# A change to a kernel

A Trainium2 kernel in Tile for eight cores. Each change is traced through the code before it is run; then its result is given, and at the end why.

## The inputs

From the reference program:

~~~python
kernel_name = 'mk_prb_d1_jaxref_r4_65530d'
_drawn_inputs = setup_float32
def setup_float32(seed: int=0):
    np.random.seed(seed)
    _w = jnp.asarray
    def _L0_attn_setup():
        import jax, jax.numpy as jnp
        import numpy as np
        B, S, D_MODEL, N_HEADS = (2, 512, 512, 16)
        HEAD_DIM = D_MODEL // N_HEADS
        ROPE_BASE = 10000.0
        def _rope_cos_sin(seq_len, head_dim, dtype):
            inv_freq = 1.0 / ROPE_BASE ** (jnp.arange(0, head_dim, 2, dtype=jnp.float32) / head_dim)
            t = jnp.arange(seq_len, dtype=jnp.float32)
            freqs = jnp.outer(t, inv_freq)
            emb = jnp.concatenate([freqs, freqs], axis=-1)
            return (jnp.cos(emb).astype(dtype), jnp.sin(emb).astype(dtype))
        def _rotate_half(x):
            half = x.shape[-1] // 2
            return jnp.concatenate([-x[..., half:], x[..., :half]], axis=-1)
        def _apply_rope(q, k):
            cos, sin = _rope_cos_sin(q.shape[2], q.shape[3], q.dtype)
            cos = cos[None, None]
            sin = sin[None, None]
            q = q * cos + _rotate_half(q) * sin
            k = k * cos + _rotate_half(k) * sin
            return (q, k)
        key = jax.random.key(0)
        kx, kq, kk, kv, ko = jax.random.split(key, 5)
        s = 1.0 / np.sqrt(D_MODEL)
        return {'x': jax.random.normal(kx, (B, S, D_MODEL), dtype=jnp.float32), 'Wq': jax.random.normal(kq, (D_MODEL, D_MODEL), dtype=jnp.float32) * s, 'Wk': jax.random.normal(kk, (D_MODEL, D_MODEL), dtype=jnp.float32) * s, 'Wv': jax.random.normal(kv, (D_MODEL, D_MODEL), dtype=jnp.float32) * s, 'Wo': jax.random.normal(ko, (D_MODEL, D_MODEL), dtype=jnp.float32) * s}
    _L0_attn_in = _L0_attn_setup()
    def _L0_ffn_setup():
        import jax, jax.numpy as jnp
        import numpy as np
        NUM_EXPERTS_PER_TOK = 2
        key = jax.random.key(0)
        k1, k2, k3, k4 = jax.random.split(key, 4)
        B, S, D, O, E = (4, 512, 512, 512, 8)
        x = jax.random.normal(k1, (B, S, D), dtype=jnp.float32)
        gate_w = jax.random.normal(k2, (E, D), dtype=jnp.float32) * (1.0 / np.sqrt(D))
        expert_w = jax.random.normal(k3, (E, O, D), dtype=jnp.float32) * (1.0 / np.sqrt(D))
        expert_b = jax.random.normal(k4, (E, O), dtype=jnp.float32) * 0.01
        return {'x': x, 'gate_w': gate_w, 'expert_w': expert_w, 'expert_b': expert_b}
    _L0_ffn_in = _L0_ffn_setup()
    _d = {'L0_attn_x': _L0_attn_in['x'], 'L0_attn_Wq': _L0_attn_in['Wq'], 'L0_attn_Wk': _L0_attn_in['Wk'], 'L0_attn_Wv': _L0_attn_in['Wv'], 'L0_attn_Wo': _L0_attn_in['Wo'], 'L0_ffn_gate_w': _L0_ffn_in['gate_w'], 'L0_ffn_expert_w': _L0_ffn_in['expert_w'], 'L0_ffn_expert_b': _L0_ffn_in['expert_b']}
    _x0 = _d['L0_attn_x']
    _d['L0_attn_x'] = jax.random.normal(jax.random.fold_in(jax.random.key(0), 1), (8, 512, 512), dtype=_x0.dtype)
    del _x0
    return _d
def setup_float32(seed=0):
    import zlib
    import numpy as np
    out = dict(_drawn_inputs(seed))
    spreads = {}
    factors = {'L0_ffn_expert_b': 8.0}
    for name, (base, spread) in spreads.items():
        noise = np.random.default_rng([zlib.crc32(name.encode()), seed]).standard_normal(out[name].shape)
        drawn = base * np.exp(spread * noise) if base else spread * noise
        out[name] = jnp.asarray(drawn.astype(out[name].dtype))
    for name, factor in factors.items():
        out[name] = (out[name] * factor).astype(out[name].dtype)
    return out
def setup_inputs():
    return {k: jnp.asarray(v).astype(jnp.bfloat16) for k, v in setup_float32(0).items()}
~~~

## The kernel

This version passes the check below.

~~~python
import numpy as np
from concourse import bass, mybir
from concourse.libnrt import (
    PhysicalAddress,
    get_dma_mask_from_physical,
    logical_to_physical_core_id,
)
DT = mybir.dt
BF = DT.bfloat16
FH = DT.float16
F32 = DT.float32
I32 = DT.int32
U16 = DT.uint16
AF = mybir.ActivationFunctionType
ALU = mybir.AluOpType
ET = mybir.EngineType
AX = mybir.AxisListType
S, D, H, HD, E = 512, 512, 16, 32, 8
C = 64
NT = S // 128
def input_shard_spec():
    return {"L0_attn_x": (("core_a", "core_b", "hbm"), None, None)}
def _rope_tables():
    import ml_dtypes
    inv = 1.0 / 10000.0 ** (np.arange(0, HD, 2, dtype=np.float32) / HD)
    fr = np.outer(np.arange(S, dtype=np.float32), inv)
    emb = np.concatenate([fr, fr], axis=-1).T
    t = np.concatenate([np.tile(np.cos(emb), (4, 1)), np.tile(np.sin(emb), (4, 1))], axis=1)
    return t.astype(ml_dtypes.bfloat16)
def _mats():
    import ml_dtypes
    perm = np.zeros((128, 128), np.float32)
    for q in range(4):
        for o in range(32):
            if o < 16:
                perm[32 * q + o + 16, 32 * q + o] = -1.0
            else:
                perm[32 * q + o - 16, 32 * q + o] = 1.0
    before = np.triu(np.ones((128, 128), np.float32), 1)
    ones = np.ones((128, 128), np.float32)
    return np.concatenate([perm, before, ones], axis=1).astype(ml_dtypes.bfloat16)
def _consts():
    import ml_dtypes
    io8 = np.tile(np.arange(E, dtype=np.float32), (128, 1))
    io64 = np.tile(np.arange(1, C + 1, dtype=np.float32), (128, 1))
    t = np.concatenate([_rope_tables().astype(np.float32), io8, io64], axis=1)
    return t.astype(ml_dtypes.bfloat16)
def _sel():
    import ml_dtypes
    return np.repeat(np.eye(E, dtype=np.float32), 128, axis=1).astype(ml_dtypes.bfloat16)
def kernel(tc, ins, outs):
    nc = tc.nc
    x_d = ins["L0_attn_x"]
    out = outs[0]
    v, sc, g, pe = nc.vector, nc.scalar, nc.gpsimd, nc.tensor
    d_mats = nc.inline_tensor(_mats())
    d_cst = nc.inline_tensor(_consts())
    d_sel = nc.inline_tensor(_sel())
    keys_np = np.concatenate([np.tile(np.arange(S), (128, 1)), np.arange(128)[:, None] + 128 * np.arange(NT)[None, :]], axis=1)
    d_keys = nc.inline_tensor(keys_np.astype(np.float32))
    scale = 1.0 / float(np.sqrt(np.float32(HD)))
    with (
        tc.sbuf_pool(name="sb", bufs=1) as sb,
        tc.sbuf_pool(name="wk", bufs=2) as wk,
        tc.sbuf_pool(name="pTp", bufs=5) as pTp,
        tc.sbuf_pool(name="sw", bufs=1) as sw,
        tc.sbuf_pool(name="rq", bufs=4) as rq,
        tc.sbuf_pool(name="rp", bufs=5) as rp,
        tc.psum_pool(name="pss", bufs=2) as pss,
        tc.psum_pool(name="psm", bufs=2) as psm,
        tc.psum_pool(name="pso", bufs=2) as pso,
    ):
        every = sb.tile([128, E, NT, D], BF, name="every")
        x = sb.tile([128, NT, D], BF, name="x")
        xr = x_d[0].rearrange("(t p) d -> p t d", p=128)
        mats = sb.tile([128, 384], BF, name="mats")
        cst = sb.tile([128, 2 * S + E + C], BF, name="cst")
        sel = sb.tile([8, E, 128], BF, name="sel")
        gw = sb.tile([8, D], BF, name="gw")
        eb = sb.tile([8, D], BF, name="eb")
        wT = {}
        xT = sb.tile([128, 4, S], BF, name="xT")
        def load(k, src):
            wT[k] = sb.tile([128, 4, 512], BF, name="w" + str(k))
            nc.sync.dma_start_transpose(out=wT[k][:], in_=src)
        sc.preload_act_table_set("natural_log_exp_and_others")
        nc.sync.dma_start(out=x[:, 0:1], in_=xr[:, 0:1])
        nc.scalar.dma_start(out=x[:, 1:2], in_=xr[:, 1:2])
        nc.sync.dma_start(out=x[:, 2:3], in_=xr[:, 2:3])
        nc.scalar.dma_start(out=x[:, 3:4], in_=xr[:, 3:4])
        nc.scalar.dma_start(out=mats[:], in_=d_mats[:, :])
        load("Wq", ins["L0_attn_Wq"][:, :])
        load("Wk", ins["L0_attn_Wk"][:, :])
        nc.sync.dma_start(out=cst[:], in_=d_cst[:, :])
        nc.sync.dma_start(out=gw[:], in_=ins["L0_ffn_gate_w"][:, :])
        nc.sync.dma_start_transpose(out=xT[:], in_=x_d[0])
        load("Wv", ins["L0_attn_Wv"][:, :])
        nc.sync.dma_start(out=eb[:], in_=ins["L0_ffn_expert_b"][:, :])
        nc.sync.dma_start(out=sel[:].rearrange("p e m -> p (e m)"), in_=d_sel[:, :])
        for e in range(E):
            load(e, ins["L0_ffn_expert_w"][e])
            if e == 4:
                load("Wo", ins["L0_attn_Wo"][:, :])
        cos, sin = cst[:, 0:512], cst[:, 512:1024]
        io8 = cst[:, 2 * S : 2 * S + E]
        io64 = cst[:, 2 * S + E :]
        perm, before, ones = (mats[:, 128 * k : 128 * k + 128] for k in range(3))
        warm = sb.tile([128, 512], BF, name="warm")
        v.memset(warm[:].bitcast(F32), 0.0)
        pw = pso.tile([128, S], F32, name="pw", tag="o")
        for k in range(8):
            pe.matmul(pw[:], lhsT=warm[:, 0:128], rhs=warm[:], start=True, stop=True)
        ident = sb.tile([128, 128], BF, name="ident")
        idn = ident[:]
        g.memset(idn, 1.0)
        g.affine_select(
            out=idn, in_=idn, pattern=[[-1, 128]], compare_op=ALU.is_equal, fill=0.0, base=0, channel_multiplier=1
        )
        for t in range(NT):
            g.memset(every[:, 1:, t].bitcast(F32), 0.0)
        eps = sb.tile([128, 1], F32, name="eps")
        v.memset(eps[:], 1e-5)
        onef = sb.tile([128, 128], F32, name="onef")
        g.memset(onef[:], 1.0)
        xnT = sb.tile([128, 4, S], BF, name="xnT")
        xn = sb.tile([128, NT, D], BF, name="xn")
        st = sb.tile([128, NT, 6], F32, name="st")
        mv = sb.tile([128, NT, 2], F32, name="mv")
        rs = sb.tile([128, NT], F32, name="rs")
        nm = sb.tile([128, NT], F32, name="nm")
        def stats(t):
            v.bn_stats(st[:, t, :], x[:, t, :])
            v.bn_aggr(mv[:, t, :], st[:, t, :])
            sc.activation(rs[:, t : t + 1], mv[:, t, 1:2], AF.Ln, bias=eps[:])
            sc.activation(rs[:, t : t + 1], rs[:, t : t + 1], AF.Exp, scale=-0.5)
        def normalise(t):
            v.tensor_scalar(xn[:, t, :], x[:, t, :], mv[:, t, 0:1], rs[:, t : t + 1], op0=ALU.subtract, op1=ALU.mult)
            tp = psm.tile([128, 4, 128], BF, name="tp", tag="m")
            for d in range(4):
                pe.transpose(tp[:, d, :], xn[:, t, d * 128 : d * 128 + 128], idn)
            sc.activation(xnT[:, :, t * 128 : t * 128 + 128], tp[:], AF.Copy)
        gT = sb.tile([128, 4, 8], BF, name="gT")
        shp = [128, NT, E]
        L = sb.tile([128, NT, E], F32, name="L")
        top = sb.tile([128, NT, 8], F32, name="top")
        ti = sb.tile([128, NT, 8], U16, name="ti")
        w12 = sb.tile([128, 2, NT], F32, name="w12")
        e2 = sb.tile([128, NT], F32, name="e2")
        gs = sb.tile([128, E], F32, name="gs")
        wg = sb.tile([128, NT, E], BF, name="wg")
        oh = sb.tile([128, 2, NT, E], F32, name="oh")
        wgT = sb.tile([8, S], BF, name="wgT")
        mk = sb.tile([128, NT, E], BF, name="mk")
        slot = sb.tile([128, NT, E], F32, name="slot")
        one = [sb.tile([128, E, C], BF, name="one%d" % i) for i in range(NT)]
        onew = [sb.tile([128, E, C], BF, name="onew%d" % i) for i in range(NT)]
        Xs = [sb.tile([128, 4, E, 2 * C], BF, name="Xs%d" % p) for p in range(2)]
        ys = [sb.tile([128, E, D], BF, name="ys%d" % p) for p in range(2)]
        bk = [sb.tile([128, E, 128], BF, name="bk%d" % p) for p in range(2)]
        def gate_weights():
            tg = psm.tile([128, 4, 8], BF, name="tg", tag="m")
            for d in range(4):
                pe.transpose(tg[:, d, :], gw[:, d * 128 : d * 128 + 128], idn[0:8, 0:8])
            v.tensor_copy(gT[:], tg[:])
        def gate():
            pl = psm.tile([128, NT + 1, E], F32, name="pl", tag="m")
            for d in range(4):
                pe.matmul(pl[:, NT, :], lhsT=ones, rhs=gT[:, d, :], start=d == 0, stop=d == 3)
            for t in range(NT):
                for d in range(4):
                    pe.matmul(pl[:, t, :], lhsT=xT[:, d, t * 128 : t * 128 + 128], rhs=gT[:, d, :], start=d == 0, stop=d == 3)
            v.tensor_copy(gs[:], pl[:, NT, :])
            v.tensor_tensor(L[:], gs[:, None, :].to_broadcast(shp), nm[:, :, None].to_broadcast(shp), op=ALU.mult)
            v.tensor_tensor(L[:], L[:], pl[:, 0:NT, :], op=ALU.add)
            for t in range(NT):
                v.max(top[:, t, :], L[:, t, :])
            for t in range(NT):
                v.max_index(ti[:, t, :], top[:, t, :], L[:, t, :])
            for k in range(2):
                v.tensor_tensor(oh[:, k], io8[:, None, :].to_broadcast(shp), ti[:, :, k : k + 1].to_broadcast(shp), op=ALU.is_equal)
            v.tensor_tensor(mk[:], oh[:, 0], oh[:, 1], op=ALU.add)
        def place():
            pp = psm.tile([128, NT, E], F32, name="pp", tag="m")
            pe.matmul(pp[:].rearrange("p t e -> p (t e)"), lhsT=before, rhs=mk[:].rearrange("p t e -> p (t e)"), start=True, stop=True)
            v.scalar_tensor_tensor(slot[:], pp[:], 1.0, mk[:], op0=ALU.add, op1=ALU.mult)
        sh = [128, E, C]
        def mark(i):
            v.tensor_tensor(
                one[i][:],
                io64[:, None, :].to_broadcast(sh),
                slot[:, i, :, None].to_broadcast(sh),
                op=ALU.is_equal,
            )
        def differ():
            v.tensor_tensor(e2[:], top[:, :, 1], top[:, :, 0], op=ALU.subtract)
            v.tensor_tensor(e2[:], e2[:], rs[:], op=ALU.mult)
        def weigh():
            sc.activation(e2[:], e2[:], AF.Exp)
            v.tensor_scalar(w12[:, 0], e2[:], 1.0, None, op0=ALU.add)
            v.reciprocal(w12[:, 0], w12[:, 0])
            v.tensor_tensor(w12[:, 1], e2[:], w12[:, 0], op=ALU.mult)
            for k in range(2):
                v.tensor_tensor(oh[:, k], oh[:, k], w12[:, k, :, None].to_broadcast(shp), op=ALU.mult)
            v.tensor_tensor(wg[:], oh[:, 0], oh[:, 1], op=ALU.add)
        def weigh_marks(i):
            g.tensor_tensor(onew[i][:], one[i][:], wg[:, i, :, None].to_broadcast(sh), op=ALU.mult)
        def dispatch(i):
            p, h = i // 2, i % 2
            for dd in range(2):
                pd = pss.tile([128, 2, E * C], F32, name="pd", tag="s")
                for k in range(2):
                    d = 2 * dd + k
                    pe.matmul(
                        pd[:, k, :],
                        lhsT=xn[:, i, d * 128 : d * 128 + 128],
                        rhs=one[i][:].rearrange("p e c -> p (e c)"),
                        start=True,
                        stop=True,
                    )
                src = pd[:].rearrange("p k (e c) -> p k e c", e=E)
                dst = Xs[p][:, 2 * dd : 2 * dd + 2, :, h * C : h * C + C]
                if dd == 0 or i < 2:
                    sc.activation(dst, src, AF.Copy)
                else:
                    v.tensor_copy(dst, src)
        def expert(p, e):
            py = pso.tile([128, D], F32, name="py", tag="o")
            for d in range(4):
                pe.matmul(py[:], lhsT=Xs[p][:, d, e, :], rhs=wT[e][:, d, :], start=d == 0, stop=d == 3)
            if e % 2 == 0:
                sc.activation(ys[p][:, e, :], py[:], AF.Copy)
            else:
                v.tensor_copy(ys[p][:, e, :], py[:])
        def back(p):
            pb = psm.tile([128, E, 128], BF, name="pb", tag="m")
            for e in range(E):
                for h in range(2):
                    pe.transpose(pb[h * C : h * C + C, e, :], onew[2 * p + h][:, e, :], idn, tile_position=(0, h * C))
            sc.activation(bk[p][:], pb[:], AF.Copy)
        def gate_transposed():
            tw = psm.tile([8, S], BF, name="tw", tag="m")
            for t in range(NT):
                pe.transpose(tw[:, t * 128 : t * 128 + 128], wg[:, t, :], idn)
            v.tensor_copy(wgT[:], tw[:])
        qk = sb.tile([128, 4, 2, S], BF, name="qk")
        t12 = {}
        pqs = {}
        def rotations(z, oo):
            for b in range(2):
                pq = pqs[z, oo]
                qs = rq.tile([128, S], BF, name="qs")
                sc.activation(qs[:], pq[b], AF.Copy)
                t1 = rp.tile([128, S], BF, name="t1")
                t2 = rp.tile([128, S], BF, name="t2")
                v.tensor_tensor(t2[:], qs[:], sin, op=ALU.mult)
                g.tensor_tensor(t1[:], qs[:], cos, op=ALU.mult)
                t12[z, 2 * oo + b] = t1, t2
        def q_product():
            for oo in range(2):
                pq = pss.tile([128, 2, S], F32, name="pq", tag="s")
                pqs[0, oo] = [pq[:, 0], pq[:, 1]]
            stats(0)
            stats(1)
            normalise(0)
            for t in range(NT):
                if t + 2 < NT:
                    stats(t + 2)
                if t + 1 < NT:
                    normalise(t + 1)
                ts = slice(t * 128, t * 128 + 128)
                for o in range(4):
                    for d in range(4):
                        pe.matmul(
                            pqs[0, o // 2][o % 2][:, ts],
                            lhsT=wT["Wq"][:, d, o * 128 : o * 128 + 128],
                            rhs=xnT[:, d, ts],
                            start=d == 0,
                            stop=d == 3,
                        )
            v.tensor_scalar(nm[:], mv[:, :, 0], -1.0, None, op0=ALU.mult)
        def k_product(oo):
            if oo:
                pq = pss.tile([128, 2, S], F32, name="pq", tag="s")
                pq = [pq[:, 0], pq[:, 1]]
            else:
                pq = [pso.tile([128, S], F32, name="pq", tag="o")[:] for _ in range(2)]
            for b in range(2):
                for d in range(4):
                    c0 = (2 * oo + b) * 128
                    pe.matmul(pq[b], lhsT=wT["Wk"][:, d, c0 : c0 + 128], rhs=xnT[:, d, :], start=d == 0, stop=d == 3)
            pqs[1, oo] = pq
        def rotate(z, o):
            t1, t2 = t12[z, o]
            pr = pso.tile([128, S], F32, name="pr", tag="o")
            pe.matmul(pr[:], lhsT=perm, rhs=t2[:], start=True, stop=True)
            v.tensor_tensor(qk[:, o, z], pr[:], t1[:], op=ALU.add)
        V = sb.tile([128, NT, H, HD + 1], BF, name="V")
        g.memset(V[:, :, :, HD : HD + 1], 1.0)
        def values(t):
            pv = psm.tile([128, D], F32, name="pv", tag="m")
            for d in range(4):
                pe.matmul(pv[:], lhsT=xnT[:, d, t * 128 : t * 128 + 128], rhs=wT["Wv"][:, d, :], start=d == 0, stop=d == 3)
            sc.activation(V[:, t, :, 0:HD], pv[:].rearrange("p (h d) -> p h d", d=HD), AF.Copy)
        mine = sb.tile([128, NT, D], BF, name="mine")
        sums = sb.tile([128, NT, H], F32, name="sums")
        aTs = sb.tile([128, NT, 4, 128], BF, name="aTs")
        ds = bass.ds
        def transposed(i, at):
            tpa = psm.tile([128, 4, 128], BF, name="tpa", tag="m")
            atf = at[:].rearrange("p h d -> p (h d)")
            for d in range(4):
                pe.transpose(tpa[:, d, :], atf[:, d * 128 : d * 128 + 128], idn)
            v.tensor_copy(aTs[:, ds(i, 1)], tpa[:, None])
        ats, avs, pTs = {}, {}, {}
        def scores(i, q):
            n = (i + 1) * 128
            ps = [pss.tile([128, 2, 512], F32, name="ps", tag="s") for _ in range(2)]
            for j in range(i + 1):
                for r in range(4):
                    p0 = 32 * r
                    pe.matmul(
                        ps[r // 2][:, r % 2, j * 128 : j * 128 + 128],
                        lhsT=qk[p0 : p0 + 32, q, 1, j * 128 : j * 128 + 128],
                        rhs=qk[p0 : p0 + 32, q, 0, i * 128 : i * 128 + 128],
                        start=True,
                        stop=True,
                        tile_position=(p0, 0),
                    )
            for k in range(2):
                pT = pTp.tile([128, 2, 512], BF, name="pT")
                sc.activation(pT[:, :, 0:n], ps[k][:, :, 0:n], AF.Exp, scale=scale)
                g.affine_select(
                    out=pT[:, :, i * 128 : n],
                    in_=pT[:, :, i * 128 : n],
                    pattern=[[0, 2], [1, 128]],
                    compare_op=ALU.is_ge,
                    fill=0.0,
                    base=0,
                    channel_multiplier=-1,
                )
                pTs[i, 2 * q + k] = pT
        def mix(i, hp):
            z, pT = hp // 4, pTs.pop((i, hp))
            if hp == 0:
                ats[i] = wk.tile([128, H, HD], BF, name="at")
            if hp % 4 == 0:
                avs[i, z] = psm.tile([128, 8, HD + 1], F32, name="av", tag="m")
            av, at = avs[i, z], ats[i]
            for hh in range(2):
                h = 2 * hp + hh
                for j in range(i + 1):
                    pe.matmul(
                        av[:, h % 8, :],
                        lhsT=pT[:, hh, j * 128 : j * 128 + 128],
                        rhs=V[:, j, h, :],
                        start=j == 0,
                        stop=j == i,
                    )
            if hp % 4 == 3:
                sm = sums[:, i, 8 * z : 8 * z + 8]
                v.tensor_copy(sm[:, :, None], av[:, :, HD : HD + 1])
                rc = wk.tile([128, 8], F32, name="rc")
                v.reciprocal(rc[:], sm)
                v.tensor_tensor(at[:, 8 * z : 8 * z + 8, :], av[:, :, 0:HD], rc[:, :, None].to_broadcast([128, 8, HD]), op=ALU.mult)
        at_s = sw.tile([128, H, HD], BF, name="at_s")
        keys = sw.tile([128, S + NT], F32, name="keys")
        def safe_heads(i, o):
            for r in range(4):
                p0 = 32 * r
                h = o * 4 + r
                ps = pss.tile([128, 2, 512], F32, name="ps", tag="s")
                qh = sw.tile([32, 1, 128], BF, name="qh")
                kh = sw.tile([32, 1, S], BF, name="kh")
                sc.activation(qh[:], qk[p0 : p0 + 32, ds(o, 1), 0, ds(i * 128, 128)], AF.Copy)
                sc.activation(kh[:], qk[p0 : p0 + 32, ds(o, 1), 1, :], AF.Copy)
                pe.matmul(ps[:, 0, :], lhsT=qh[:, 0, :], rhs=kh[:, 0, :], start=True, stop=True)
                sf = sw.tile([128, 512], F32, name="sf")
                v.tensor_scalar(sf[:], keys[:, 0:S], keys[:, ds(i + S, 1)], -3.0e38, op0=ALU.is_gt, op1=ALU.mult)
                v.scalar_tensor_tensor(sf[:], ps[:, 0, :], scale, sf[:], op0=ALU.mult, op1=ALU.add)
                mx = sw.tile([128, 1], F32, name="mx")
                v.reduce_max(mx[:], sf[:], axis=AX.X)
                v.tensor_scalar(sf[:], sf[:], mx[:], None, op0=ALU.subtract)
                P = sw.tile([128, 512], BF, name="P")
                sc.activation(P[:], sf[:], AF.Exp)
                tpp = psm.tile([128, 4, 128], BF, name="tpp", tag="m")
                for j in range(NT):
                    pe.transpose(tpp[:, j, :], P[:, j * 128 : j * 128 + 128], idn)
                PT = sw.tile([128, 4, 128], BF, name="PT")
                v.tensor_copy(PT[:], tpp[:])
                av = psm.tile([128, 1, HD + 1], F32, name="av", tag="m")
                for j in range(NT):
                    pe.matmul(
                        av[:, 0, :],
                        lhsT=PT[:, j, :],
                        rhs=V[:, j, ds(h, 1), :].rearrange("p a c -> p (a c)"),
                        start=j == 0,
                        stop=j == NT - 1,
                    )
                rc = sw.tile([128, 1], F32, name="rcs")
                v.reciprocal(rc[:], av[:, 0, HD : HD + 1])
                v.tensor_scalar(at_s[:, ds(h, 1), :], av[:, :, 0:HD], rc[:], None, op0=ALU.mult)
        pos = {}
        def combine(i, c0, c1, es=range(E)):
            p, h = i // 2, i % 2
            if es[0] == 0:
                pos[i, c0] = pso.tile([128, D], F32, name="po", tag="o")
            for e in es:
                pe.matmul(
                    pos[i, c0][:, c0:c1],
                    lhsT=bk[p][h * C : h * C + C, e, :],
                    rhs=ys[p][h * C : h * C + C, e, c0:c1],
                    start=e == 0,
                    stop=False,
                    tile_position=(h * C, 0),
                )
        def dense(i):
            po = pso.tile([128, D], F32, name="po", tag="o")
            for e in range(E):
                pb = psm.tile([128, 128], F32, name="pb", tag="m")
                pe.matmul(pb[:], lhsT=sel[:, e, :], rhs=wgT[:, ds(i * 128, 128)], start=True, stop=True)
                wb = sw.tile([128, 128], BF, name="wb")
                sc.activation(wb[:], pb[:], AF.Copy)
                xe = sw.tile([128, 4, 128], BF, name="xe")
                v.tensor_tensor(xe[:], xnT[:, :, ds(i * 128, 128)], wb[:, None, :].to_broadcast([128, 4, 128]), op=ALU.mult)
                for d in range(4):
                    pe.matmul(po[:], lhsT=xe[:, d, :], rhs=wT[e][:, d, :], start=e == 0 and d == 0, stop=False)
            return po
        def complete(i, c0, c1, po=None):
            po = po or pos.pop((i, c0))
            pe.matmul(po[:, c0:c1], lhsT=wgT[:, ds(i * 128, 128)], rhs=eb[:, c0:c1], start=False, stop=False)
            for d in range(4):
                lhsT = aTs[:, ds(i, 1), d, :].rearrange("p a t -> p (a t)")
                pe.matmul(po[:, c0:c1], lhsT=lhsT, rhs=wT["Wo"][:, d, c0:c1], start=False, stop=d == 3)
            v.tensor_tensor(mine[:, ds(i, 1), c0:c1], po[:, None, c0:c1], x[:, ds(i, 1), c0:c1], op=ALU.add)
        def send(k, i, c0, c1):
            recv = cc.sems[k]
            for arm in tc.SwitchCoreId([ET.Pool], n=128):
                r = arm.logical % 8
                base = arm.logical - r
                phys = [logical_to_physical_core_id(base + q, arm.node_id_4) for q in range(8)]
                if r == 0:
                    if k == 0:
                        cc.wait_entry_barrier(synchronizes=[every[:]])
                    inc = sum(bin(get_dma_mask_from_physical(phys[q], phys[0])).count("1") for q in range(1, 8))
                    cc.wait_inc(recv, inc, acquire=[every[:, :, i, c0:c1]])
                else:
                    pa = PhysicalAddress.from_phys(phys[0])
                    cc.remote_dma(
                        every[:, r, i, c0:c1],
                        mine[:, i, c0:c1],
                        remote_sem=recv,
                        pid=pa.pnc,
                        routing_id=pa.rid,
                        dma_engine_mask=get_dma_mask_from_physical(phys[r], phys[0]),
                    )
            o_i = out[:, i * 128 : i * 128 + 128, c0:c1].rearrange("b p d -> p b d")
            nc.sync.dma_start(out=o_i[:, 0], in_=mine[:, i, c0:c1])
            nc.sync.dma_start(out=o_i[:, 1:8], in_=every[:, 1:8, i, c0:c1])
        group = [list(range(8))]
        flag = sb.tile([128, 1], F32, name="flag")
        flags = sb.tile([128, 8, 1], F32, name="flags")
        ri = sb.tile([128, 1], I32, name="ri")
        def check():
            ok = sb.tile([128, NT * H], F32, name="ok")
            oks = sb.tile([128, 1], F32, name="oks")
            sf = sums[:].rearrange("p t h -> p (t h)")
            v.tensor_scalar(ok[:], sf, 1e-25, None, op0=ALU.is_ge)
            v.scalar_tensor_tensor(ok[:], sf, 1e25, ok[:], op0=ALU.is_le, op1=ALU.mult)
            v.reduce_sum(oks[:], ok[:], axis=AX.X)
            most = sb.tile([128, 1], F32, name="most")
            v.reduce_max(most[:], slot[:].rearrange("p t e -> p (t e)"), axis=AX.X)
            v.tensor_scalar(most[:], most[:], float(C), None, op0=ALU.is_le)
            v.tensor_tensor(oks[:], oks[:], most[:], op=ALU.mult)
            pc = psm.tile([128, 1], F32, name="pc", tag="m")
            pe.matmul(pc[:], lhsT=onef[:], rhs=oks[:], start=True, stop=True)
            v.tensor_scalar(flag[:], pc[:], float(128 * NT * H) - 0.5, None, op0=ALU.is_lt)
        cc = None
        with tc.manual_schedule(engines={ET.PE, ET.Pool, ET.DVE, ET.Activation}):
            q_product()
            gate_weights()
            rotations(0, 0)
            rotations(0, 1)
            k_product(0)
            gate()
            k_product(1)
            rotate(0, 0)
            rotate(0, 1)
            place()
            mark(0)
            mark(1)
            rotations(1, 0)
            values(0)
            rotations(1, 1)
            differ()
            values(1)
            dispatch(0)
            weigh()
            rotate(1, 0)
            rotate(1, 1)
            weigh_marks(0)
            weigh_marks(1)
            values(2)
            mark(2)
            dispatch(1)
            mark(3)
            rotate(0, 2)
            rotate(0, 3)
            values(3)
            expert(0, 0)
            dispatch(2)
            expert(0, 1)
            weigh_marks(2)
            weigh_marks(3)
            dispatch(3)
            pairs = [(i, q) for i in range(NT) for q in range(4)]
            fill = [(4, expert, (0, 2)), (1, rotate, (1, 2)), (1, rotate, (1, 3))]
            fill += [(4, expert, (0, e)) for e in range(3, E)]
            fill += [(2, gate_transposed, ()), (2, back, (0,))]
            fill += [(4, expert, (1, e)) for e in range(E)]
            fill += [(2, back, (1,))]
            for e in range(0, E, 2):
                fill += [(1, combine, (0, 0, 512, (e, e + 1))), (1, combine, (1, 0, 512, (e, e + 1)))]
            fill += [(5, complete, (0, 0, 512)), (0, send, (0, 0, 0, 512))]
            fill += [(5, complete, (1, 0, 512)), (0, send, (1, 1, 0, 512))]
            for e in range(0, E, 2):
                fill += [(1, combine, (2, 0, 512, (e, e + 1))), (1, combine, (3, 0, 256, (e, e + 1)))]
            fill += [(5, complete, (2, 0, 512)), (0, send, (2, 2, 0, 512))]
            total = float(sum(f[0] for f in fill))
            done = 0.0
            n = len(pairs)
            def step(u):
                nonlocal done
                if u < n:
                    i, q = pairs[u]
                    scores(i, q)
                while fill and done < total * (u + 1) / (n + 1):
                    c, f, a = fill.pop(0)
                    f(*a)
                    done += c
                if u:
                    i, q = pairs[u - 1]
                    mix(i, 2 * q)
                    mix(i, 2 * q + 1)
                    if q == 1 and i > 0:
                        transposed(i - 1, ats[i - 1])
            for u in range(7):
                step(u)
            g.memset(every[:, 0, 0, 0:2].bitcast(F32), 0.0)
        with (
            tc.collective(replica_groups=group, shared_outs=[every[:], flags[:]], sems=NT + 2) as cc,
            tc.manual_schedule(engines={ET.PE, ET.Pool}),
        ):
            for u in range(7, n + 1):
                step(u)
            for c, f, a in fill:
                f(*a)
            combine(3, 256, 512)
            transposed(3, ats[3])
            complete(3, 0, 256)
            send(3, 3, 0, 256)
            complete(3, 256, 512)
            send(4, 3, 256, 512)
            check()
            cc.remote_dma_broadcast_einops(flags[:], flag[:], remote_sem=cc.sems[NT + 1], repeat="R p f -> S p R f")
            cc.wait_inc(cc.sems[NT + 1], 16, acquire=[flags[:]])
            v.reduce_sum(flag[:], flags[:].rearrange("p r f -> p (r f)"), axis=AX.X)
            v.tensor_copy(ri[:], flag[:])
        rv = nc.values_load(ri[0:1, 0:1], min_val=0, max_val=8)
        with tc.If(rv > 0):
            nc.sync.dma_start(out=keys[:], in_=d_keys[:, :])
            with tc.For_i(0, NT, 1) as i:
                with tc.For_i(0, 4, 1) as o:
                    safe_heads(i, o)
                transposed(i, at_s)
                complete(i, 0, 512, dense(i))
            with tc.collective(replica_groups=group, shared_outs=[every[:]], sems=1) as cc2:
                cc2.remote_dma_broadcast_einops(every[:], mine[:], remote_sem=cc2.sems[0], repeat="R p t d -> S p R t d")
                cc2.wait_inc(cc2.sems[0], 16, acquire=[every[:]])
            nc.sync.dma_start(out=out.rearrange("b (t p) d -> p b t d", p=128), in_=every[:])
~~~

## The check

Each version is built for the chip and then run in the instruction-level simulator with its race detector on. The run must end, and the outputs must be finite and agree with the reference within bounds. A version can fail by a data race, a semaphore race, a deadlock, NaN or inf, wrong values, a read of memory that it has not written, or a refusal by the build. The simulator fills memory that was never written with NaN and refuses most reads of bytes that still belong to an earlier tile. Tile gives a tile its slot at its first write; tiles of one tag take their slots in the order in which the code first writes them, while other ready work may be reordered; a deadlock over slots is found when the kernel is built.

## Change 1, to the kernel above

~~~diff
--- before.py
+++ after.py
@@ -101,6 +101,7 @@
             load(e, ins["L0_ffn_expert_w"][e])
             if e == 4:
                 load("Wo", ins["L0_attn_Wo"][:, :])
+        pid = nc.sync.partition_id()
         cos, sin = cst[:, 0:512], cst[:, 512:1024]
         io8 = cst[:, 2 * S : 2 * S + E]
         io64 = cst[:, 2 * S + E :]
@@ -116,8 +117,6 @@
         g.affine_select(
             out=idn, in_=idn, pattern=[[-1, 128]], compare_op=ALU.is_equal, fill=0.0, base=0, channel_multiplier=1
         )
-        for t in range(NT):
-            g.memset(every[:, 1:, t].bitcast(F32), 0.0)
         eps = sb.tile([128, 1], F32, name="eps")
         v.memset(eps[:], 1e-5)
         onef = sb.tile([128, 128], F32, name="onef")
@@ -432,30 +431,19 @@
                 lhsT = aTs[:, ds(i, 1), d, :].rearrange("p a t -> p (a t)")
                 pe.matmul(po[:, c0:c1], lhsT=lhsT, rhs=wT["Wo"][:, d, c0:c1], start=False, stop=d == 3)
             v.tensor_tensor(mine[:, ds(i, 1), c0:c1], po[:, None, c0:c1], x[:, ds(i, 1), c0:c1], op=ALU.add)
+        pieces = []
         def send(k, i, c0, c1):
-            recv = cc.sems[k]
-            for arm in tc.SwitchCoreId([ET.Pool], n=128):
-                r = arm.logical % 8
-                base = arm.logical - r
-                phys = [logical_to_physical_core_id(base + q, arm.node_id_4) for q in range(8)]
-                if r == 0:
-                    if k == 0:
-                        cc.wait_entry_barrier(synchronizes=[every[:]])
-                    inc = sum(bin(get_dma_mask_from_physical(phys[q], phys[0])).count("1") for q in range(1, 8))
-                    cc.wait_inc(recv, inc, acquire=[every[:, :, i, c0:c1]])
-                else:
-                    pa = PhysicalAddress.from_phys(phys[0])
-                    cc.remote_dma(
-                        every[:, r, i, c0:c1],
-                        mine[:, i, c0:c1],
-                        remote_sem=recv,
-                        pid=pa.pnc,
-                        routing_id=pa.rid,
-                        dma_engine_mask=get_dma_mask_from_physical(phys[r], phys[0]),
-                    )
-            o_i = out[:, i * 128 : i * 128 + 128, c0:c1].rearrange("b p d -> p b d")
-            nc.sync.dma_start(out=o_i[:, 0], in_=mine[:, i, c0:c1])
-            nc.sync.dma_start(out=o_i[:, 1:8], in_=every[:, 1:8, i, c0:c1])
+            cc.remote_dma_broadcast_einops(every[:, :, i, c0:c1], mine[:, i, c0:c1], remote_sem=cc.sems[k], repeat="R p d -> S p R d")
+            pieces.append((k, i, c0, c1))
+        def receive():
+            k, i, c0, c1 = pieces.pop(0)
+            cc.wait_inc(cc.sems[k], 16, acquire=[every[:, :, i, c0:c1]])
+            outs_.append((i, c0, c1))
+        outs_ = []
+        def write():
+            for i, c0, c1 in outs_:
+                o_i = out[:, i * 128 : i * 128 + 128, c0:c1].rearrange("b p d -> p b d")
+                nc.sync.dma_start(out=o_i, in_=every[:, :, i, c0:c1])
         group = [list(range(8))]
         flag = sb.tile([128, 1], F32, name="flag")
         flags = sb.tile([128, 8, 1], F32, name="flags")
@@ -516,12 +504,13 @@
             fill = [(4, expert, (0, 2)), (1, rotate, (1, 2)), (1, rotate, (1, 3))]
             fill += [(4, expert, (0, e)) for e in range(3, E)]
             fill += [(2, gate_transposed, ()), (2, back, (0,))]
-            fill += [(4, expert, (1, e)) for e in range(E)]
-            fill += [(2, back, (1,))]
             for e in range(0, E, 2):
                 fill += [(1, combine, (0, 0, 512, (e, e + 1))), (1, combine, (1, 0, 512, (e, e + 1)))]
             fill += [(5, complete, (0, 0, 512)), (0, send, (0, 0, 0, 512))]
-            fill += [(5, complete, (1, 0, 512)), (0, send, (1, 1, 0, 512))]
+            fill += [(4, expert, (1, e)) for e in range(4)]
+            fill += [(5, complete, (1, 0, 512)), (0, receive, ()), (0, send, (1, 1, 0, 512))]
+            fill += [(4, expert, (1, e)) for e in range(4, 8)]
+            fill += [(2, back, (1,)), (0, receive, ())]
             for e in range(0, E, 2):
                 fill += [(1, combine, (2, 0, 512, (e, e + 1))), (1, combine, (3, 0, 256, (e, e + 1)))]
             fill += [(5, complete, (2, 0, 512)), (0, send, (2, 2, 0, 512))]
@@ -561,8 +550,14 @@
             complete(3, 256, 512)
             send(4, 3, 256, 512)
             check()
+            receive()
             cc.remote_dma_broadcast_einops(flags[:], flag[:], remote_sem=cc.sems[NT + 1], repeat="R p f -> S p R f")
             cc.wait_inc(cc.sems[NT + 1], 16, acquire=[flags[:]])
+            receive()
+            receive()
+            for arm in tc.Switch({ET.SP: pid}, 8):
+                if arm == 0:
+                    write()
             v.reduce_sum(flag[:], flags[:].rearrange("p r f -> p (r f)"), axis=AX.X)
             v.tensor_copy(ri[:], flag[:])
         rv = nc.values_load(ri[0:1, 0:1], min_val=0, max_val=8)
~~~

### Trace

1. The diff, in order.
- `pid = nc.sync.partition_id()`: a register value on SP, used later by a Switch.
- The loop `g.memset(every[:, 1:, t]...)` goes: four Pool writes to `every` removed.
- `send` becomes `cc.remote_dma_broadcast_einops(every[:, :, i, c0:c1], mine[:, i, c0:c1], remote_sem=cc.sems[k])` plus an append to `pieces`. The `SwitchCoreId`, the entry barrier and the output DMAs leave it.
- `receive` pops a piece and waits 16 on `cc.sems[k]`; `write` holds the output DMAs.
- `fill` is reordered: combines of rows 0 and 1 and `complete(0)` move ahead of `expert(1, e)`; `complete(1)` comes after four of those experts. This touches `pso` tag "o", `aTs`, `bk`, `ys` and `wgT`.
- The tail gets three `receive()` calls and a Switch on SP that calls `write()`.

2. Receive count. `send` runs for k = 0, 1, 2 from `fill` and k = 3, 4 at the tail, making five pieces. `receive()` stands twice in `fill`, once after `check()` and twice after the flags wait: five. Pops go in order 0 to 4. The first `receive` follows send 0 and the second follows send 1, so no pop meets an empty list. Each `cc.sems[k]` has one broadcast and one wait of 16, the count that the unchanged flags broadcast also uses. The semaphore indices 0 to 4 and `NT + 1` = 5 fit `sems=NT + 2` = 6.

3. What replaces the removed memset? The broadcast pattern "R p d -> S p R d" fills all eight R places of `every[:, :, i, c0:c1]`, own core included. The pieces cover i = 0, 1, 2 whole and i = 3 as 0:256 and 256:512. `write` reads the same ranges after all five waits. Coverage is full. The entry barrier named in the old `send` is not called in the new one; whether the broadcast call or the collective supplies it lies in code not printed.

4. Slots of `pso`, two for tag "o". After `combine` on rows 0 and 1, `po` of row 0 and `po` of row 1 hold both. `complete(0)` frees one. Then `expert(1, 0)` to `expert(1, 3)` each need a `py` while row 1's `po` stays open. If slots come from a free pool, each `py` reuses the same one after its copy to `ys[1]`, and nothing stalls. Tile allocates from a free pool, so this closes, with less overlap.

5. Where does each `fill` entry land? The sum: 4+1+1 = 6, five experts give 26, `gate_transposed` 28, `back(0)` 30, eight combines 38, `complete(0)` 43, four experts 59, `complete(1)` 64, four experts 80, `back(1)` 82, eight combines 90, `complete(2)` 95. So `total` = 95, and `while fill and done < total * (u + 1) / (n + 1)` has n + 1 = 17, which is 5.588 per step.
- u = 0, bound 5.59: done 4, 5, 6.
- u = 1, bound 11.18: 10, 14.
- u = 2, bound 16.76: 18.
- u = 3, bound 22.35: 22, 26.
- u = 4, bound 27.94: `gate_transposed`, 28.
- u = 5, bound 33.53: `back(0)` 30, then combines to 34.
- u = 6, bound 39.12: four combines to 38; 38 < 39.12, so `complete(0)` is popped, 43; stop.

6. Does `send(0)` meet `cc = None`? It is next with cost 0, but 43 < 39.12 is false, so it stays until u = 7, bound 44.7, inside the collective. That suspicion closes.

7. Does `complete(0)` at u = 6 have its inputs? It reads `wgT` (written by `gate_transposed` at u = 4), `eb`, `wT["Wo"]`, and `aTs[:, ds(i, 1), d, :]` with i = 0. The only writer of `aTs` is `v.tensor_copy(aTs[:, ds(i, 1)], tpa[:, None])` in `transposed`. In `step`, `transposed(i - 1, ats[i - 1])` stands below the `while` loop, under `if q == 1 and i > 0`. For row 0 this needs `pairs[u - 1]` = (1, 1), which is index 5, so u = 6. Within step 6 the order is `scores(1, 2)`, the fill loop with `complete(0)`, then `mix` twice, then `transposed(0, ats[0])`. The four matmuls that read `aTs[:, 0]` are therefore issued before its write.

8. Can the order be repaired by dependencies? Tile derives read-after-write from the order of the code. A later write gives the earlier read only a write-after-read edge, so DVE's copy waits for PE, not the reverse. PE is under `manual_schedule`, and the transposes into `tpa` also come after these matmuls there. No earlier call writes `aTs`: steps 0 to 5 have `pairs[u - 1]` up to (1, 0), with no q == 1 at i > 0. So at the read the tile has had no write at all, nor a slot.

9. Comparison with the order before the change: `complete(0)` was popped from done = 72, where u + 1 must exceed 72 / 5.588 = 12.9, so u = 12, six steps after `transposed(0)`. The old order kept the read after the write; the new one does not.

10. Row 1. u = 7, bound 44.7: 47; u = 8, bound 50.3: 51; u = 9, bound 55.9: 55, 59; u = 10, bound 61.5: 59 < 61.5 pops `complete(1)`. `transposed(1)` needs `pairs[u - 1]` = (2, 1), index 9, so u = 10, again below the fill loop. The same fault occurs with `aTs[:, 1]`. Row 2: `complete(2)` starts at done = 90, popped at u = 16 (bound 89.4 at u = 15 is already met), while `transposed(2)` runs at u = 14; that one is in order.

11. The Switch at the tail: arm 0 alone writes, on SP's queue, from `every` after the acquires. No conflict with the fallback's writes shows in the printed lines, since Tile orders accesses to `out` and `every`.

12. Weighing. The read in step 7 is fixed by arithmetic, holds on every schedule and on every core, and comes before any remote traffic. `aTs` has received no write, so its bytes are unwritten memory, NaN in the simulator. The forecast is a refused read of never-written data; a build-time complaint about a tile read before its first write, or NaN carried to the output, is the less likely face of the same fault. The unseen entry barrier ranks below it.

Verdict before the run: it reads memory that it has not written, or goes out of bounds (chance of passing: 4 in 100).

### Result

The version read memory that it had not written, or went out of bounds.

~~~text
concourse.bass_interp.WorkerFailure: Worker process crashed during simulation: 1 (exit code 1), 2 (exit code 1), 3 (exit code 1), 4 (exit code 1), 5 (exit code 1), 6 (exit code 1), 7 (exit code 1), 8 (exit code 1)
Worker 1 raised RuntimeError: Attempt to read data for sbuf tensor aTs_225 (id: 66) accessed memory that's uninitialized
(The other workers' errors are in this exception's `raised`, and on stderr.)
~~~

## Trying a fix

Step 7 found this fault, and step 10 its repeat for row 1: `aTs_225` in worker 1's message is the tile `aTs`. A repair must place `transposed` before each `complete`. At `q == 0` row `i - 1` is already fully mixed, so the new `fill` order can stay.

~~~diff
--- before.py
+++ after.py
@@ -531,5 +531,5 @@
                     mix(i, 2 * q)
                     mix(i, 2 * q + 1)
-                    if q == 1 and i > 0:
+                    if q == 0 and i > 0:
                         transposed(i - 1, ats[i - 1])
             for u in range(7):
~~~

The transposes move to u = 5, 9 and 13; the completes stay at 6, 10 and 16. Rows 0 to 2 finish mixing at u = 4, 8 and 12. New risk: `tpa` now takes a `psm` slot while `av` is open, and `back(1)` follows at u = 14; two slots suffice from a free pool, as `py` beside the open `po` already built. The hidden risks are the remote part and `out` written on one core only; neither looks faulty. Chance of passing: 80 in 100.

The patched version passed the check.

The run confirms that the read of `aTs` is cured and that the `psm` and `pso` slots close; the patched version was not run on a chip. No order is added beyond the transposes' earlier place. They now follow a row's last `mix` by one step instead of two, and `complete` stands one step behind them for rows 0 and 1. Moving those `complete` entries later in `fill` would be another place. The whole change is kept.

## Why change 1 failed

The rule that decides the case is program order of write and read: Tile derives an edge only from the order in which the code writes the accesses, so a write that stands later cannot feed an earlier read. Before the change, 72 units of `fill` ahead of `complete(0)` kept it behind its transpose; nothing else tied the two. A chip would be harmed: leftover bytes would be multiplied by `Wo` into `mine`.

The trace in hindsight. Step 7 decided it. Steps 5, 9 and 10 recount correctly. The message settles the face of the fault that step 12 left open: an uninitialized read in simulation, neither a build refusal nor a NaN output. Step 4 holds too: the failing version was built and reached simulation, although four `py` tiles are written while row 1's `po` is open. The fault of row 1 in step 10 is absent from the patched version, where `transposed(1)` comes at u = 9 and `complete(1)` at u = 10. Step 3's entry barrier rested on lines not printed; the patched version keeps the broadcast calls, and it passed.

To carry over. When entries of a weighted `fill` list are moved, recount the step at which each is popped against the step, and the place within that step, where its inputs such as `aTs` are written.
